# A change to a kernel

A Trainium2 kernel in Tile for eight cores. Each change is traced through the code before it is run; then its result is given, and at the end why.

## The inputs

From the reference program:

~~~python
kernel_name = 'mk_decoder_postln_d1_seqx_r4_0be323'
~~~

The reference program's inputs, by name, type and shape, before any split over the cores:

~~~text
x: bfloat16 [16, 256, 256]
ctx_1024: bfloat16 [16, 256, 256]
L0_attn_A: bfloat16 [256]
L0_attn_B: bfloat16 [256, 256]
L0_attn_W: bfloat16 [256, 256]
L0_attn_b: bfloat16 [256]
L0_xattn_Wq: bfloat16 [256, 256]
L0_xattn_bq: bfloat16 [256]
L0_xattn_Wk: bfloat16 [256, 256]
L0_xattn_bk: bfloat16 [256]
L0_xattn_Wv: bfloat16 [256, 256]
L0_xattn_bv: bfloat16 [256]
L0_xattn_Wo: bfloat16 [256, 256]
L0_xattn_bo: bfloat16 [256]
L0_ffn_router_w1: bfloat16 [256, 128]
L0_ffn_router_w2: bfloat16 [128, 16]
L0_ffn_w1: bfloat16 [16, 256, 512]
L0_ffn_w2: bfloat16 [16, 256, 512]
L0_ffn_w3: bfloat16 [16, 512, 256]
~~~

## The kernel

This version passes the check below.

~~~python
import numpy as np
import ml_dtypes
from contextlib import ExitStack
from types import SimpleNamespace
import concourse.bass as bass
from concourse import mybir
F32 = mybir.dt.float32
BF16 = mybir.dt.bfloat16
I32 = mybir.dt.int32
ACT = mybir.ActivationFunctionType
ALU = mybir.AluOpType
PSUM = bass.MemoryType.PSUM
WIN = 50
QW = 178
NPM = 5
def input_shard_spec():
    ax = ("core_a", "core_b", "hbm")
    return {"x": (ax, None, None), "ctx_1024": (ax, None, None)}
def _consts():
    pos = np.arange(256, dtype=np.float64)
    inv = 1.0 / 10000.0 ** (np.arange(0, 16, 2) / 16.0)
    fr = pos[None, :] * np.concatenate([inv, inv])[:, None]
    sgn = np.where(np.arange(16) < 8, -1.0, 1.0)[:, None]
    cos, sin = np.cos(fr), np.sin(fr) * sgn
    tabq = np.tile(np.concatenate([cos, sin], 0) / 4.0, (4, 1))
    tabkc = np.tile(cos, (8, 1))
    tabks = np.tile(sin, (8, 1))
    k = np.arange(128)[:, None]
    q = np.arange(256)[None, :]
    m0 = (np.abs(q - k) <= WIN).astype(np.float64)
    m1 = (np.abs(q - k - 128) <= WIN).astype(np.float64)
    ex = np.zeros((128, 2, 128))
    for hf in range(2):
        for j in range(4):
            for i in range(32):
                ex[(hf * 4 + j) * 16 + i % 16, hf, j * 32 + i] = 1
    iota = np.tile(np.arange(256)[None, :], (128, 1))
    parts = [np.eye(128), tabq, tabkc, tabks, m0, m1, ex.reshape(128, 256), iota]
    return np.concatenate(parts, 1).astype(ml_dtypes.bfloat16)
def _body(kx, safe):
    with ExitStack() as st:
        tc, nc, ins, out = kx.tc, kx.tc.nc, kx.ins, kx.out
        cb, cf, ti = kx.cb, kx.cf, kx.ti
        PE, DVE, SC, GP = nc.tensor, nc.vector, nc.scalar, nc.gpsimd
        cp = st.enter_context(tc.tile_pool(name="cp", bufs=1))
        wp = st.enter_context(tc.tile_pool(name="wp", bufs=1))
        rp = st.enter_context(tc.tile_pool(name="rp", bufs=2))
        psA = st.enter_context(tc.tile_pool(name="psA", bufs=2, space=PSUM))
        psB = st.enter_context(tc.tile_pool(name="psB", bufs=2, space=PSUM))
        psC = st.enter_context(tc.tile_pool(name="psC", bufs=1, space=PSUM))
        def pA2():
            return psA.tile([128, 1024], F32, tag="A", name="psA2")
        half = []
        def pA(dt=F32):
            if not half:
                t = pA2()
                half.extend([t[:, 512:1024], t[:, 0:512]])
            v = half.pop()
            return v if dt == F32 else v.bitcast(BF16)
        def pB(dt=F32):
            t = psB.tile([128, 512], F32, tag="B", name="psB1")
            return t[:] if dt == F32 else t[:].bitcast(BF16)
        cd = psC.tile([128, 1024], F32, name="cd")
        def pD(dt=F32):
            v = cd[:, 512:1024]
            return v if dt == F32 else v.bitcast(BF16)
        cbt = cp.tile([128, 1920], BF16, name="cbt")
        def shared(tag, nm, kb=4):
            return cp.tile([128, kb * 512], BF16, tag=tag, name=nm)
        s5 = shared("S5", "xcn")
        xn = s5[:, 0:1024].rearrange("p (a b) -> p a b", a=4)
        cn = s5[:, 1024:2048].rearrange("p (a b) -> p a b", a=4)
        wn = {}
        s1 = shared("S1", "wn1")
        s3 = shared("S3", "wn2")
        s2 = shared("S2", "wtr")
        s4 = shared("S4", "xcT")
        s6 = shared("S6", "vaug")
        s7 = shared("S7", "kqcat", 9)
        def part(t, i, a=2):
            return t[:, i * 512:(i + 1) * 512].rearrange("p (a b) -> p a b", a=a)
        for i, n in enumerate(("L0_attn_B", "L0_attn_W", "L0_xattn_Wq", "L0_xattn_Wk")):
            wn[n] = part(s1, i)
        for i, n in enumerate(("L0_xattn_Wv", "L0_xattn_Wo")):
            wn[n] = part(s3, i)
        rows = cp.tile([1, 6, 256], BF16, name="rows")
        cft = cp.tile([128, 130], F32, name="cft")
        tit = cp.tile([16, 256], I32, name="tit")
        rw1 = cp.tile([128, 2, 128], BF16, name="rw1")
        rw2 = cp.tile([128, 16], BF16, name="rw2")
        def wload(eng, n):
            eng.dma_start(out=wn[n], in_=ins[n][:, :].rearrange("(j p) f -> p j f", p=128))
        def xload(b):
            nc.sync.dma_start(out=xn[:, 2 * b:2 * b + 2, :], in_=ins["x"][b].rearrange("(h p) d -> p h d", p=128))
        xload(0)
        nc.scalar.dma_start(out=cbt[:, 0:128], in_=cb[:, 0:128])
        wload(nc.sync, "L0_attn_B")
        nc.scalar.dma_start(out=cn, in_=ins["ctx_1024"][:, :, :].rearrange("b (h p) d -> p (b h) d", p=128))
        for i, n in enumerate(("L0_attn_A", "L0_xattn_bk", "L0_attn_b", "L0_xattn_bq", "L0_xattn_bv", "L0_xattn_bo")):
            nc.gpsimd.dma_start(out=rows[0:1, i, :], in_=ins[n][:].rearrange("(o d) -> o d", o=1))
        wload(nc.sync, "L0_attn_W")
        xload(1)
        wload(nc.scalar, "L0_xattn_Wk")
        wload(nc.sync, "L0_xattn_Wq")
        nc.scalar.dma_start(out=cbt[:, 128:], in_=cb[:, 128:])
        wload(nc.sync, "L0_xattn_Wv")
        nc.sync.dma_start(out=cft[:], in_=cf[:, :])
        wload(nc.sync, "L0_xattn_Wo")
        nc.sync.dma_start(out=rw1[:], in_=ins["L0_ffn_router_w1"][:, :].rearrange("(j p) f -> p j f", p=128))
        nc.sync.dma_start(out=rw2[:], in_=ins["L0_ffn_router_w2"][:, :])
        nc.sync.dma_start(out=tit[:], in_=ti[:, :])
        wg = []
        for g in range(4):
            wt = wp.tile([128, 12288], BF16, name=f"wt{g}")
            v = (wt[:, 0:4096].rearrange("p (e j f) -> p e j f", e=4, j=2),
                 wt[:, 4096:8192].rearrange("p (e j f) -> p e j f", e=4, j=2),
                 wt[:, 8192:12288].rearrange("p (e j f) -> p e j f", e=4, j=4))
            wg.append(v)
            for t, n in zip(v, ("L0_ffn_w1", "L0_ffn_w2", "L0_ffn_w3")):
                nc.sync.dma_start(out=t, in_=ins[n][g * 4:(g + 1) * 4].rearrange("e (j p) f -> p e j f", p=128))
        o = 128
        ident = cbt[:, 0:128]
        tabq = cbt[:, o:o + 256]; o += 256
        tabkc = cbt[:, o:o + 256]; o += 256
        tabks = cbt[:, o:o + 256]; o += 256
        mask = cbt[:, o:o + 512]; o += 512
        expand = cbt[:, o:o + 256]; o += 256
        iota = cbt[:, o:o + 256]
        identf = cft[:, 0:128]
        ones = cp.tile([1, 256], BF16, name="ones")
        DVE.memset(ones[:], 1.0)
        onec = cp.tile([128, 1], BF16, name="onec")
        DVE.memset(onec[:], 1.0)
        mhalf = cp.tile([128, 2], F32, name="mhalf")
        DVE.memset(mhalf[:], -0.5)
        vaug = s6[:].rearrange("p (a h i) -> p a h i", a=4, i=32)
        DVE.memset(s6[:], 1.0)
        rw1f = None
        rw2f = cp.tile([128, 16], F32, name="rw2f")
        pms = []
        for i in range(NPM):
            pm = cp.tile([128, 1336], BF16, name=f"pm{i}")
            pms.append(pm)
            DVE.memset(pm[:], 0.0)
        xT = s4[:, 0:1024].rearrange("p (a b) -> p a b", a=2)
        cT = s4[:, 1024:2048].rearrange("p (a b) -> p a b", a=2)
        def tr_act(src, dst, b, cpy, pool=None):
            p = (pool or pA)(BF16)
            for d in range(2):
                for t in range(2):
                    PE.transpose(p[:, d * 256 + t * 128:d * 256 + (t + 1) * 128], src[:, b * 2 + t, d * 128:(d + 1) * 128], ident)
            cpy(dst[:, :, b * 256:(b + 1) * 256], p[:, 0:512].rearrange("p (d t) -> p d t", d=2))
        def tr_w(n):
            p = pA(BF16)
            for k in range(2):
                for j in range(2):
                    PE.transpose(p[:, k * 256 + j * 128:k * 256 + (j + 1) * 128], wn[n][:, j, k * 128:(k + 1) * 128], ident)
            return p[:, 0:512]
        flat = lambda t: t.rearrange("p a b -> p (a b)")
        BT = part(s2, 0)
        WT = part(s2, 1)
        cols = cp.tile([128, 10], F32, name="cols")
        bperm = cp.tile([1, 16, 32], BF16, name="bperm")
        bks = cp.tile([1, 16, 16], BF16, name="bks")
        def acols():
            pcol = pD()
            PE.matmul(pcol[:, 0:1], rows[:, 0, 0:128], ones[0:1, 0:1], start=True, stop=True)
            PE.matmul(pcol[:, 1:2], rows[:, 0, 128:256], ones[0:1, 0:1], start=True, stop=True)
            DVE.tensor_copy(cols[:, 0:2], pcol[:, 0:2])
        hT = cp.tile([128, 2, 512], BF16, name="hT")
        def ssm(b):
            cs = slice(b * 256, (b + 1) * 256)
            pu = pB()
            for n in range(2):
                for k in range(2):
                    PE.matmul(pu[:, n * 256:(n + 1) * 256], BT[:, k, n * 128:(n + 1) * 128], xT[:, k, cs], start=(k == 0), stop=(k == 1))
            for n in range(2):
                DVE.tensor_tensor_scan(hT[:, n, cs], cols[:, n:n + 1].broadcast_to([128, 256]),
                                       pu[:, n * 256:(n + 1) * 256], 0.0, ALU.mult, ALU.add)
        def rstd_of(mv, nm):
            ve = rp.tile([128, 2], F32, name="ve" + nm, tag="ve")
            r = rp.tile([128, 2], F32, name="rstd" + nm, tag="rstd")
            GP.tensor_scalar(ve[:], mv[:, :, 1], 1e-5, None, ALU.add)
            GP.tensor_tensor(r[:], ve[:], mhalf[:], ALU.pow)
            return r
        x1t = cp.tile([128, 1024], F32, tag="S8", name="x1")
        x1 = x1t[:].rearrange("p (a b) -> p a b", a=4)
        x1T = cp.tile([128, 2, 512], BF16, name="x1T")
        def ln1_a(b):
            py = pB()
            for h in range(2):
                t = 2 * b + h
                pys = py[:, h * 256:(h + 1) * 256]
                PE.matmul(pys, ones[0:1, 0:128], rows[0:1, 2, :], start=(h == 0), stop=False, skip_group_check=True)
                PE.matmul(pys, ident, xn[:, t, :], start=False, stop=False, skip_group_check=True)
            return py
        def ln1_b(b, py):
            mv = rp.tile([128, 2, 2], F32, name="mv1", tag="mv")
            for n in range(2):
                for h in range(2):
                    t = 2 * b + h
                    PE.matmul(py[:, h * 256:(h + 1) * 256], hT[:, n, t * 128:(t + 1) * 128], WT[:, n, :], start=False, stop=(n == 1), skip_group_check=True)
            for h in range(2):
                bs = rp.tile([128, 6], F32, name="bs", tag="bs", bufs=4)
                DVE.bn_stats(bs[:], py[:, h * 256:(h + 1) * 256])
                DVE.bn_aggr(mv[:, h, :], bs[:])
            r = rstd_of(mv, "1")
            for h in range(2):
                DVE.tensor_scalar(x1[:, 2 * b + h, :], py[:, h * 256:(h + 1) * 256], mv[:, h, 0:1], r[:, h:h + 1], ALU.subtract, ALU.mult)
        def ln1_c(b):
            pt = pB()
            for h in range(2):
                for d in range(2):
                    PE.transpose(pt[:, d * 256 + h * 128:d * 256 + (h + 1) * 128], x1[:, 2 * b + h, d * 128:(d + 1) * 128], identf)
            SC.copy(x1T[:, :, b * 256:(b + 1) * 256], pt.rearrange("p (d t) -> p d t", d=2))
        wkA = s2[:, 1024:1536].rearrange("p (k h i) -> p k h i", k=2, i=16)
        wkB = s2[:, 1536:2048].rearrange("p (k h i) -> p k h i", k=2, i=16)
        wq = cp.tile([128, 2, 16, 32], BF16, name="wq")
        wvT = part(s3, 2)
        woT = part(s3, 3)
        kr = cp.tile([128, 2, 512], BF16, name="kr")
        kcat = s7[:, 0:2048].rearrange("p (a b) -> p a b", a=4)
        qcat = s7[:, 2048:4096].rearrange("p (a b) -> p a b", a=4)
        def prep_k():
            hv = lambda i: rows[:, i, :].rearrange("o (h i) -> o h i", i=16)
            GP.tensor_copy(bks[:, :, 0:8], hv(1)[:, :, 8:16])
            GP.tensor_copy(bks[:, :, 8:16], hv(1)[:, :, 0:8])
            GP.tensor_copy(bperm[:, :, 0:16], hv(3))
            GP.tensor_copy(bperm[:, :, 16:24], hv(3)[:, :, 8:16])
            GP.tensor_copy(bperm[:, :, 24:32], hv(3)[:, :, 0:8])
            srcs = [bperm[:].rearrange("o h i -> o (h i)")[:, g * 128:(g + 1) * 128] for g in range(4)]
            srcs += [rows[:, 1, 0:128], rows[:, 1, 128:256]]
            srcs += [bks[:].rearrange("o h i -> o (h i)")[:, g * 128:(g + 1) * 128] for g in range(2)]
            return srcs
        def kqcols(srcs):
            pc = pD()
            for i, s in enumerate(srcs):
                PE.matmul(pc[:, i:i + 1], s, ones[0:1, 0:1], start=True, stop=True)
            DVE.tensor_copy(cols[:, 2:10], pc[:, 0:8])
        def prep_wk():
            pv = tr_w("L0_xattn_Wk").rearrange("p (k h i) -> p k h i", k=2, i=16)
            SC.copy(wkA, pv)
            SC.copy(wkB[:, :, :, 0:8], pv[:, :, :, 8:16])
            SC.copy(wkB[:, :, :, 8:16], pv[:, :, :, 0:8])
        def prep_q():
            pv = tr_w("L0_xattn_Wq").rearrange("p (k h i) -> p k h i", k=2, i=16)
            SC.copy(wq[:, :, :, 0:16], pv)
            SC.copy(wq[:, :, :, 16:24], pv[:, :, :, 8:16])
            SC.copy(wq[:, :, :, 24:32], pv[:, :, :, 0:8])
        def kproj(b):
            pK = pB if b else pA
            cs = slice(b * 256, (b + 1) * 256)
            for m in range(2):
                p = pK()
                for i, wk in enumerate((wkA, wkB)):
                    for k in range(2):
                        PE.matmul(p[:, i * 256:(i + 1) * 256], wk[:, k].rearrange("p h i -> p (h i)")[:, m * 128:(m + 1) * 128], cT[:, k, cs], start=(k == 0), stop=(k == 1))
                t1 = rp.tile([128, 256], BF16, name="t1", tag="t1")
                t2 = rp.tile([128, 256], BF16, name="t2", tag="t2")
                DVE.scalar_tensor_tensor(t1[:], p[:, 0:256], cols[:, 6 + m:7 + m], tabkc, ALU.add, ALU.mult)
                DVE.scalar_tensor_tensor(t2[:], p[:, 256:512], cols[:, 8 + m:9 + m], tabks, ALU.add, ALU.mult)
                DVE.tensor_tensor(kr[:, m, cs], t1[:], t2[:], ALU.add)
        def kexp(b):
            pK = pB if b else pA
            cs = slice(b * 256, (b + 1) * 256)
            for gg in range(2):
                p = pK()
                for i in range(2):
                    PE.matmul(p[:, i * 256:(i + 1) * 256], expand[:, i * 128:(i + 1) * 128], kr[:, gg, cs], start=True, stop=True)
                SC.copy(kcat[:, gg * 2:gg * 2 + 2, cs], p.rearrange("p (g t) -> p g t", g=2))
        def vproj(b):
            p = pB() if b else pA()
            for h in range(2):
                t = 2 * b + h
                ps = p[:, h * 256:(h + 1) * 256]
                for k in range(2):
                    PE.matmul(ps, cT[:, k, t * 128:(t + 1) * 128], wvT[:, k, :], start=(k == 0), stop=False)
                PE.matmul(ps, ones[0:1, 0:128], rows[0:1, 4, :], start=False, stop=True)
            for h in range(2):
                SC.copy(vaug[:, 2 * b + h, :, 0:16], p[:, h * 256:(h + 1) * 256].rearrange("p (h i) -> p h i", i=16))
        def qproj(b):
            cs = slice(b * 256, (b + 1) * 256)
            for gg in range(2):
                p = pB()
                for i in range(2):
                    g = gg * 2 + i
                    for k in range(2):
                        PE.matmul(p[:, i * 256:(i + 1) * 256], wq[:, k, g * 4:(g + 1) * 4, :].rearrange("p h i -> p (h i)"), x1T[:, k, cs], start=(k == 0), stop=(k == 1))
                for i in range(2):
                    g = gg * 2 + i
                    DVE.scalar_tensor_tensor(qcat[:, g, cs], p[:, i * 256:(i + 1) * 256], cols[:, 2 + g:3 + g], tabq, ALU.add, ALU.mult)
        attnT = cp.tile([128, 2, 512], BF16, name="attnT")
        pmi = [0]
        mband = bass.AP(tensor=mask.tensor, offset=mask.offset, ap=[mask.ap[0], [0, 2], [334, 2], [1, QW]])
        sums = cp.tile([128, 4, 16], F32, name="sums")
        if safe:
            mbias = cp.tile([128, 512], F32, name="mbias")
            DVE.tensor_scalar(mbias[:], mask, -1.0, 1e9, ALU.add, ALU.mult)
        def safe_pm(b, i):
            pm = pms[pmi[0] % NPM]
            pmi[0] += 1
            c = b * 256
            for u in range(2):
                j = (i % 2) * 2 + u
                r = slice(32 * j, 32 * j + 32)
                for qt in range(2):
                    S = pA()
                    PE.matmul(S[:, 0:256], qcat[r, i // 2, c + qt * 128:c + (qt + 1) * 128], kcat[r, i // 2, c:c + 256], start=True, stop=True)
                    sm = rp.tile([128, 256], F32, name="sm", tag="th", bufs=1)
                    mx = rp.tile([128, 1], F32, name="mx", tag="mx")
                    e = rp.tile([128, 256], BF16, name="e", tag="t1")
                    DVE.tensor_tensor(sm[:], S[:, 0:256], mbias[:, qt * 256:(qt + 1) * 256], ALU.add)
                    DVE.tensor_reduce(mx[:], sm[:], mybir.AxisListType.X, ALU.max)
                    DVE.tensor_scalar(mx[:], mx[:], -1.0, None, ALU.mult)
                    SC.activation(e[:], sm[:], ACT.Exp, bias=mx[:, 0:1])
                    pt = pA(BF16)
                    for kt in range(2):
                        PE.transpose(pt[:, kt * 128:(kt + 1) * 128], e[:, kt * 128:(kt + 1) * 128], ident)
                    DVE.tensor_copy(pm[:, u * 668:u * 668 + 512].rearrange("p (k x) -> p k x", k=2)[:, :, qt * 128:(qt + 1) * 128],
                                    pt[:, 0:256].rearrange("p (k x) -> p k x", k=2))
            return pm
        def attn(b):
            c = b * 256
            pvs = [pB(), pB()] if b else [cd[:, 0:512], cd[:, 512:1024]]
            blk = lambda t, w: t.rearrange("p (k w) -> p k w", w=w)[:, :, 0:QW]
            def scores(i):
                sc = pA2()[:]
                for kt in range(2):
                    for u in range(2):
                        j = (i % 2) * 2 + u
                        r = slice(32 * j, 32 * j + 32)
                        PE.matmul(sc[:, u * 512 + kt * 256:u * 512 + kt * 256 + QW], kcat[r, i // 2, c + kt * 128:c + (kt + 1) * 128],
                                  qcat[r, i // 2, c + 78 * kt:c + 78 * kt + QW], start=True, stop=True)
                return sc
            def softm(sc):
                pm = pms[pmi[0] % NPM]
                pmi[0] += 1
                v = blk(pm[:], 334)
                SC.activation(v, blk(sc, 256), ACT.Exp)
                v4 = v.rearrange("p (u k) w -> p u k w", u=2)
                DVE.tensor_tensor(v4, v4, mband, ALU.mult)
                return pm
            def pv(i, pm):
                for u in range(2):
                    h = i * 2 + u
                    for qt in range(2):
                        for kt in range(2):
                            o_ = u * 668 + kt * 256 + qt * 128
                            PE.matmul(pvs[qt][:, h * 32:h * 32 + 17], pm[:, o_:o_ + 128],
                                      vaug[:, b * 2 + kt, h, 0:17], start=(kt == 0), stop=(kt == 1))
            pl = []
            for i in range(8):
                pl.append(safe_pm(b, i) if safe else softm(scores(i)))
                if i >= 2:
                    pv(i - 2, pl[i - 2])
            pv(6, pl[6])
            pv(7, pl[7])
            p = pD(BF16) if b else cd[:, 0:512].bitcast(BF16)
            for qt in range(2):
                rec = rp.tile([128, 16], F32, name="rec", tag="rec")
                at = rp.tile([128, 256], BF16, name="at", tag="at")
                v = pvs[qt].rearrange("p (h w) -> p h w", w=32)
                if not safe:
                    SC.copy(sums[:, b * 2 + qt, :], v[:, :, 16])
                DVE.reciprocal(rec[:], v[:, :, 16])
                DVE.tensor_tensor(at[:].rearrange("p (h w) -> p h w", w=16), v[:, :, 0:16],
                                  rec[:].rearrange("p (h o) -> p h o", o=1).broadcast_to([128, 16, 16]), ALU.mult)
                for d in range(2):
                    PE.transpose(p[:, d * 256 + qt * 128:d * 256 + (qt + 1) * 128], at[:, d * 128:(d + 1) * 128], ident)
            SC.copy(attnT[:, :, c:c + 256], p[:, 0:512].rearrange("p (d t) -> p d t", d=2))
        x2 = cp.tile([128, 4, 256], F32, name="x2")
        x2b = cp.tile([128, 4, 256], BF16, name="x2b")
        def post(b):
            x2p = rp.tile([128, 2, 256], F32, name="x2p", tag="x2p")
            mv = rp.tile([128, 2, 2], F32, name="mv2", tag="mv")
            p = pD()
            for h in range(2):
                t = 2 * b + h
                ps = p[:, h * 256:(h + 1) * 256]
                for d in range(2):
                    PE.matmul(ps, attnT[:, d, t * 128:(t + 1) * 128], woT[:, d, :], start=(d == 0), stop=False)
                PE.matmul(ps, ones[0:1, 0:128], rows[0:1, 5, :], start=False, stop=True)
            for h in range(2):
                t = 2 * b + h
                DVE.tensor_tensor(x2p[:, h, :], p[:, h * 256:(h + 1) * 256], x1[:, t, :], ALU.add)
                bs = rp.tile([128, 6], F32, name="bs", tag="bs", bufs=4)
                DVE.bn_stats(bs[:], x2p[:, h, :])
                DVE.bn_aggr(mv[:, h, :], bs[:])
            r = rstd_of(mv, "2")
            for h in range(2):
                t = 2 * b + h
                DVE.tensor_scalar(x2[:, t, :], x2p[:, h, :], mv[:, h, 0:1], r[:, h:h + 1], ALU.subtract, ALU.mult)
                GP.tensor_copy(x2b[:, t, :], x2[:, t, :])
            pt = pD()
            for h in range(2):
                for d in range(2):
                    PE.transpose(pt[:, d * 256 + h * 128:d * 256 + (h + 1) * 128], x2[:, 2 * b + h, d * 128:(d + 1) * 128], identf)
            hi = rp.tile([128, 512], BF16, name="hi", tag="hi")
            lo = rp.tile([128, 512], BF16, name="lo", tag="lo")
            SC.copy(hi[:], pt)
            DVE.tensor_tensor(lo[:], pt, hi[:], ALU.subtract)
            return hi, lo
        def router(b, hi, lo):
            ph = pD()
            for i, t in enumerate((hi, lo)):
                for k in range(2):
                    PE.matmul(ph[:, 0:256], rw1[:, k, :], t[:, k * 256:(k + 1) * 256], start=(i == 0 and k == 0), stop=(i == 1 and k == 1))
            th = rp.tile([128, 256], F32, name="th", tag="th", bufs=1)
            sh = rp.tile([128, 256], F32, name="sh", tag="sh", bufs=1)
            SC.activation(th[:], ph[:, 0:256], ACT.Tanh, scale=0.5)
            DVE.scalar_tensor_tensor(sh[:], th[:], 1.0, ph[:, 0:256], ALU.add, ALU.mult)
            pl = pD()
            PE.matmul(pl[0:16, 0:256], rw2f[:], sh[:], start=True, stop=True)
            lv = rp.tile([16, 320], F32, name="lv", tag="lv")
            lw = rp.tile([16, 256], F32, name="lw", tag="lw")
            DVE.scalar_tensor_tensor(lv[:, 0:256].bitcast(I32), pl[0:16, 0:256].bitcast(I32), -256, tit[:], ALU.bitwise_and, ALU.bitwise_or)
            nm = rp.tile([16, 1], F32, name="nm", tag="nm")
            cur = lv[:, 0:256]
            for r in range(8):
                v = lv[:, 256 + 8 * r:264 + 8 * r]
                DVE.max(v, cur)
                if r == 0:
                    GP.tensor_scalar(nm[:], lv[:, 256:257], -1.0, None, ALU.mult)
                if r < 7:
                    DVE.match_replace(lw[:], v, cur, -3.0e38)
                    cur = lw[:]
            return lv, nm
        def route(b, lv, nm):
            ez = rp.tile([16, 320], F32, name="ez", tag="ez")
            Z = rp.tile([16, 2], F32, name="Z", tag="Z")
            SC.activation(ez[:], lv[:], ACT.Exp, bias=nm[:, 0:1])
            ii = rp.tile([16, 64], I32, name="ii", tag="ii")
            idx = rp.tile([16, 64], BF16, name="idx", tag="idx")
            DVE.tensor_scalar(ii[:], lv[:, 256:320].bitcast(I32), 255, None, ALU.bitwise_and)
            DVE.tensor_copy(idx[:], ii[:])
            DVE.tensor_reduce(Z[:, 0:1], ez[:, 0:256], mybir.AxisListType.X, ALU.add)
            DVE.tensor_reduce(Z[:, 1:2], ez[:, 256:320], mybir.AxisListType.X, ALU.add)
            S2 = rp.tile([16, 1], F32, name="S2", tag="S2")
            DVE.scalar_tensor_tensor(S2[:], Z[:, 0:1], 1e-9, Z[:, 1:2], ALU.mult, ALU.add)
            DVE.reciprocal(S2[:], S2[:])
            wv = rp.tile([16, 64], BF16, name="wv", tag="wv")
            DVE.tensor_scalar(wv[:], ez[:, 256:320], S2[:, 0:1], None, ALU.mult)
            return idx, wv
        XTs, PTs = [], []
        Zl = []
        def gather(b, idx, wv):
            XT = shared("S1" if b == 0 else "S3", f"XT{b}")[:].rearrange("p (d e c) -> p d e c", d=2, e=16)
            PTt = cp.tile([128, 1024], F32, tag="S8", name="PT1")[:].bitcast(BF16) if b else shared("S4", "PT0")[:]
            PT = PTt.rearrange("p (e c) -> p e c", e=8)
            P = shared("S5", f"P{b}")[:].rearrange("p (d e c) -> p d e c", d=2, e=16)
            ib = rp.tile([128, 2, 512], BF16, name="ib", tag="ib", bufs=1)
            for eg in range(2):
                pi = pD()
                for e in range(8):
                    ee = eg * 8 + e
                    PE.matmul(pi[:, e * 64:(e + 1) * 64], ident[0:16, ee:ee + 1].broadcast_to([16, 128]), idx[:], start=True, stop=True)
                SC.copy(ib[:, eg, :], pi)
                for hf in range(2):
                    DVE.tensor_scalar(P[:, hf, eg * 8:(eg + 1) * 8, :].rearrange("p e c -> p (e c)"), ib[:, eg, :], cft[:, 128 + hf:129 + hf], None, ALU.is_equal)
                for dt in range(2):
                    pg = pB()
                    for hf in range(2):
                        PE.matmul(pg, x2b[:, b * 2 + hf, dt * 128:(dt + 1) * 128],
                                  P[:, hf, eg * 8:(eg + 1) * 8, :].rearrange("p e c -> p (e c)"), start=(hf == 0), stop=(hf == 1))
                    dst = XT[:, dt, eg * 8:(eg + 1) * 8, :].rearrange("p e c -> p (e c)")
                    (SC.copy if dt == 0 else DVE.tensor_copy)(dst, pg)
            pc = pD()
            for i, t in enumerate((idx, wv)):
                for par in range(2):
                    PE.matmul(pc[par * 64:(par + 1) * 64, i * 8:(i + 1) * 8], t[:], ident[0:16, par:16:2], start=True, stop=True)
            wc = rp.tile([128, 16], F32, name="wc", tag="wc")
            DVE.tensor_copy(wc[:], pc[:, 0:16])
            for p_ in range(8):
                DVE.tensor_scalar(PT[:, p_, :], iota, wc[:, p_:p_ + 1], wc[:, 8 + p_:9 + p_], ALU.is_equal, ALU.mult)
            XTs.append(XT)
            PTs.append(PT)
        def ffn(b):
            XT, PT = XTs[b], PTs[b]
            acc = cd[:, 0:512]
            Zt = shared("S6", f"Z{b}")[:].rearrange("p (e c) -> p e c", e=8)
            def combine(p_):
                for hf in range(2):
                    PE.matmul(acc[:, hf * 256:(hf + 1) * 256], PT[:, p_, hf * 128:(hf + 1) * 128], Zt[:, p_],
                              start=(p_ == 0 and hf == 0), stop=(p_ == 7), skip_group_check=True)
            for p_ in range(8):
                w1, w2, w3 = wg[p_ // 2]
                pa = pA2()
                pg, pv = pa[:, 0:512], pa[:, 512:1024]
                for w, pp in ((w1, pg), (w2, pv)):
                    for i in range(2):
                        e = 2 * p_ + i
                        for ft in range(4):
                            for dt in range(2):
                                PE.matmul(pp[:, i * 256 + ft * 64:i * 256 + (ft + 1) * 64], w[:, e % 4, dt, ft * 128:(ft + 1) * 128], XT[:, dt, e, :],
                                          start=(dt == 0), stop=(dt == 1))
                sg = rp.tile([128, 512], BF16, name="sg", tag="sg", bufs=3)
                SC.activation(sg[:], pg, ACT.Silu)
                hh = rp.tile([128, 8, 64], BF16, name="hh", tag="hh", bufs=3)
                DVE.tensor_tensor(hh[:].rearrange("p a b -> p (a b)"), pv, sg[:], ALU.mult)
                py = pB()
                for ft in range(4):
                    for i in range(2):
                        e = 2 * p_ + i
                        PE.matmul(py[i * 64:(i + 1) * 64, 0:256], hh[:, i * 4 + ft, :], w3[:, e % 4, ft, :], start=(ft == 0), stop=(ft == 3))
                (SC.copy if p_ % 2 else DVE.tensor_copy)(Zt[:, p_], py[:, 0:256])
                if p_ > 1:
                    combine(p_ - 2)
            combine(6)
            combine(7)
            return acc
        def tail(b, acc):
            chk = b == 0 and not safe
            W = 514 if chk else 512
            fin = cp.tile([128, W], BF16, name=f"fin{b}")
            if chk:
                ok = rp.tile([128, 64], F32, name="ok", tag="ok")
                okc = rp.tile([128, 1], F32, name="okc", tag="okc")
                sf = sums[:].rearrange("p a b -> p (a b)")
                DVE.tensor_scalar(ok[:], sf, 1e30, None, ALU.is_lt)
                DVE.scalar_tensor_tensor(ok[:], sf, 1e-25, ok[:], ALU.is_gt, ALU.mult)
                DVE.tensor_reduce(okc[:], ok[:], mybir.AxisListType.X, ALU.min)
                DVE.tensor_copy(fin[:, 512:514], okc[:, 0:1].broadcast_to([128, 2]))
            x3p = rp.tile([128, 2, 256], F32, name="x3p", tag="x2p")
            mv = rp.tile([128, 2, 2], F32, name="mv3", tag="mv")
            for h in range(2):
                DVE.tensor_tensor(x3p[:, h, :], acc[:, h * 256:(h + 1) * 256], x2[:, 2 * b + h, :], ALU.add)
                bs = rp.tile([128, 6], F32, name="bs", tag="bs", bufs=4)
                DVE.bn_stats(bs[:], x3p[:, h, :])
                DVE.bn_aggr(mv[:, h, :], bs[:])
            r = rstd_of(mv, "3")
            for h in range(2):
                DVE.tensor_scalar(fin[:, h * 256:(h + 1) * 256], x3p[:, h, :], mv[:, h, 0:1], r[:, h:h + 1], ALU.subtract, ALU.mult)
            evt = shared("S7", "every0", 9) if b == 0 else wp.tile([128, 12288], BF16, tag="wt0", name="every1")
            ev = evt[:, 0:8 * W].rearrange("p (r f) -> p r f", r=8)
            with tc.collective(replica_groups=[list(range(8))], shared_outs=[ev], sems=1) as cc:
                (recv,) = cc.sems
                cc.remote_dma_broadcast_einops(ev, fin[:], remote_sem=recv, repeat="R p f -> S p R f")
                cc.wait_inc(recv, 16, acquire=[ev])
            for h, eng in ((0, nc.sync), (1, nc.scalar)):
                eng.dma_start(out=out[:, :, :].rearrange("(r b) (h p) d -> b h p r d", r=8, p=128)[b, h],
                              in_=ev[:, :, h * 256:(h + 1) * 256])
            if chk:
                okr = rp.tile([128, 1], BF16, name="okr", tag="okr")
                DVE.tensor_reduce(okr[:], ev[:, :, 512], mybir.AxisListType.X, ALU.min)
                po = pD()
                PE.matmul(po[0:1, 0:1], okr[:], onec[:], start=True, stop=True)
                DVE.tensor_copy(kx.okn[:], po[0:1, 0:1])
        with tc.manual_schedule(engines={mybir.EngineType.PE}):
            tr_act(xn, xT, 0, DVE.tensor_copy)
            DVE.tensor_copy(flat(BT), tr_w("L0_attn_B"))
            acols()
            ssm(0)
            SC.copy(flat(WT), tr_w("L0_attn_W"))
            tr_act(cn, cT, 0, SC.copy)
            srcs = prep_k()
            prep_wk()
            py = ln1_a(0)
            prep_q()
            ln1_b(0, py)
            kqcols(srcs)
            kproj(0)
            tr_act(xn, xT, 1, DVE.tensor_copy)
            SC.copy(flat(wvT), tr_w("L0_xattn_Wv"))
            vproj(0)
            kexp(0)
            ssm(1)
            ln1_c(0)
            qproj(0)
        attn(0)
        SC.copy(flat(woT), tr_w("L0_xattn_Wo"))
        GP.tensor_scalar(rw2f[:], rw2[:], 0.5, None, ALU.mult)
        hl = post(0)
        rt = router(0, *hl)
        ln1_b(1, ln1_a(1))
        ln1_c(1)
        tr_act(cn, cT, 1, SC.copy, pB)
        kproj(1)
        kexp(1)
        vproj(1)
        qproj(1)
        attn(1)
        iw = route(0, *rt)
        gather(0, *iw)
        hl = post(1)
        rt = router(1, *hl)
        acc = ffn(0)
        iw = route(1, *rt)
        gather(1, *iw)
        tail(0, acc)
        acc = ffn(1)
        tail(1, acc)
def kernel(tc, ins, outs):
    nc = tc.nc
    cb_np = _consts()
    cb = nc.inline_tensor(cb_np, name="cb")
    cf_np = np.zeros((128, 130), np.float32)
    cf_np[:, :128] = np.eye(128)
    cf_np[:, 128] = np.arange(128)
    cf_np[:, 129] = np.arange(128) + 128
    cf = nc.inline_tensor(cf_np, name="cf")
    ti = nc.inline_tensor(np.tile(np.arange(256, dtype=np.int32)[None, :], (16, 1)), name="ti")
    kx = SimpleNamespace(tc=tc, ins=ins, out=outs[0], cb=cb, cf=cf, ti=ti)
    with tc.tile_pool(name="gp", bufs=1) as gp:
        kx.okn = gp.tile([1, 1], I32, name="okn")
        _body(kx, False)
        n = nc.values_load(kx.okn[:], min_val=0, max_val=128)
        with tc.If(n < 128, preferred_fallthrough_block=False):
            _body(kx, True)
~~~

## The check

Each version is built for the chip and then run in the instruction-level simulator with its race detector on. The run must end, and the outputs must be finite and agree with the reference within bounds. A version can fail by a data race, a semaphore race, a deadlock, NaN or inf, wrong values, a read of memory that it has not written, or a refusal by the build. The simulator fills memory that was never written with NaN and refuses most reads of bytes that still belong to an earlier tile. Tile gives a tile its slot at its first write; tiles of one tag take their slots in the order in which the code first writes them, while other ready work may be reordered; a deadlock over slots is found when the kernel is built.

## Change 1, to the kernel above

~~~diff
--- before.py
+++ after.py
@@ -127,6 +127,11 @@
         expand = cbt[:, o:o + 256]; o += 256
         iota = cbt[:, o:o + 256]
         identf = cft[:, 0:128]
+        wz = cp.tile([128, 512], BF16, name="wz")
+        DVE.memset(wz[:], 0.0)
+        def warm(n):
+            for _ in range(n):
+                PE.matmul(cd[:, 0:512], wz[:, 0:128], wz[:], start=True, stop=True)
         ones = cp.tile([1, 256], BF16, name="ones")
         DVE.memset(ones[:], 1.0)
         onec = cp.tile([128, 1], BF16, name="onec")
@@ -134,14 +139,14 @@
         mhalf = cp.tile([128, 2], F32, name="mhalf")
         DVE.memset(mhalf[:], -0.5)
         vaug = s6[:].rearrange("p (a h i) -> p a h i", a=4, i=32)
-        DVE.memset(s6[:], 1.0)
+        DVE.memset(vaug[:, :, :, 16:17], 1.0)
         rw1f = None
         rw2f = cp.tile([128, 16], F32, name="rw2f")
         pms = []
         for i in range(NPM):
             pm = cp.tile([128, 1336], BF16, name=f"pm{i}")
             pms.append(pm)
-            DVE.memset(pm[:], 0.0)
+            DVE.memset(pm[:].rearrange("p (u x) -> p u x", u=2)[:, :, QW:334], 0.0)
         xT = s4[:, 0:1024].rearrange("p (a b) -> p a b", a=2)
         cT = s4[:, 1024:2048].rearrange("p (a b) -> p a b", a=2)
         def tr_act(src, dst, b, cpy, pool=None):
@@ -546,26 +551,30 @@
                 PE.matmul(po[0:1, 0:1], okr[:], onec[:], start=True, stop=True)
                 DVE.tensor_copy(kx.okn[:], po[0:1, 0:1])
         with tc.manual_schedule(engines={mybir.EngineType.PE}):
+            warm(5)
             tr_act(xn, xT, 0, DVE.tensor_copy)
+            warm(2)
             DVE.tensor_copy(flat(BT), tr_w("L0_attn_B"))
             acols()
             ssm(0)
             SC.copy(flat(WT), tr_w("L0_attn_W"))
             tr_act(cn, cT, 0, SC.copy)
+            py = ln1_a(0)
             srcs = prep_k()
             prep_wk()
-            py = ln1_a(0)
             prep_q()
+            SC.copy(flat(wvT), tr_w("L0_xattn_Wv"))
             ln1_b(0, py)
             kqcols(srcs)
             kproj(0)
+            vproj(0)
             tr_act(xn, xT, 1, DVE.tensor_copy)
-            SC.copy(flat(wvT), tr_w("L0_xattn_Wv"))
-            vproj(0)
             kexp(0)
+            warm(2)
+            ln1_c(0)
+            warm(2)
+            qproj(0)
             ssm(1)
-            ln1_c(0)
-            qproj(0)
         attn(0)
         SC.copy(flat(woT), tr_w("L0_xattn_Wo"))
         GP.tensor_scalar(rw2f[:], rw2[:], 0.5, None, ALU.mult)
~~~

### Trace

1. The diff, hunk by hunk.
   - Setup: new SBUF tile `wz` (pool `cp`, [128, 512] BF16, own tag), zeroed on VectorE. `warm(n)` issues n matmuls into `cd[:, 0:512]`, the first bank of `cd`.
   - `s6` memset: only column 16 of each 32-wide head in `vaug`.
   - `pm` memset: only columns 178..333 of each 668-wide half.
   - Schedule: `warm(5)`, `warm(2)`, `warm(2)`, `warm(2)`. `ln1_a(0)` now precedes `prep_k`, the `wvT` copy precedes `ln1_b(0)`, `vproj(0)` precedes `tr_act(xn, xT, 1)`, and `ssm(1)` follows `qproj(0)`. Tags A and B are touched.

2. Operands of `warm`. `wz[:, 0:128]` is a 128x128 stationary operand and `wz[:]` a 128x512 moving one. The output is 512 fp32, one 2 KiB bank, which is the Trainium skill's limit on its PSUM page. `DVE.memset(wz[:], 0.0)` writes every byte before the first matmul in code, and Tile orders the pair across engines. The operands are legal and written.

3. Does `warm` damage anything held in `cd`? `acols` and `kqcols` use `pD()`, which is `cd[:, 512:1024]`, the other bank. The PSUM page says `first_mm` clears only the bank holding the output, so bits in the second bank survive. The first real use of `cd[:, 0:512]` is `pvs[0]` in `attn(0)`, after all eleven warm matmuls in the manually ordered PE stream. That use starts with `start=(kt == 0)`, and its group closes at kt=1 before the next column group opens. No engine reads the warm output, and VectorE's reads of `cols` data sit in a different bank. This closes.

4. Are the `vaug` bytes that get read all written? `pv` reads `vaug[:, b * 2 + kt, h, 0:17]`. `vproj` writes `vaug[:, 2 * b + h, :, 0:16]` for h=0,1, so a = 0,1 for b=0 and 2,3 for b=1. The memset covers column 16 for all four a and all sixteen heads. Columns 17..31 are never read; later `Zt` takes tag S6 under its own tile and writes all of `Zt[:, p_]` for each p_ before `combine(p_)`. All 17 columns have a writer.

5. Does `pm` have a hole? `pv` reads 128 columns from `u * 668 + kt * 256 + qt * 128`. For u=0 the starts are 0, 128, 256 and 384, so 0..511 is read; for u=1, 668..1179.
   `softm` writes `blk(pm[:], 334)`: blocks k=0..3 at 0, 334, 668 and 1002, each 178 wide. That is 0..177 and 334..511, then 668..845 and 1002..1179.
   The new memset writes u*668+178 to u*668+333: 178..333 and 846..1001. The union is exactly 0..511 and 668..1179. Columns 512..667 and 1180..1335 are unread.

6. Does the gap stay zero when a buffer is reused? With `NPM = 5`, i=0 and i=5 share pm0. Both write the same 178-wide blocks, `mband` is applied only on `v4`, and nothing touches 178..333. For b=1 the counter continues at 8, with the same geometry. In the safe body, `safe_pm` writes u*668 + kt*256 + qt*128 for both qt and both k, all of 0..511, so it needs no zero. Sound.

7. Tag B with the moved `ln1_a(0)`. First writes on B are now `ssm(0)` pu (slot 0), `py` (slot 1), `ln1_c(0)` pt (slot 0, after the scans read pu), `qproj` p (slot 1, after `x1` is written from py), `qproj` p (slot 0, after the `x1T` copy), `ssm(1)` pu (slot 1, after VectorE reads qproj's first p). Each wait is on a consumer whose PE inputs come earlier. No cycle.
   Does anything clear `py`'s bank between `ln1_a` and `ln1_b`? `prep_wk`, `prep_q` and `wvT` use `pA`, other banks. The open partial survives.

8. Tag A, half by half: xT0, BT (tile 0); WT, cT0 (1); Wk, Wq (2); Wv, kproj m=0 (3); kproj m=1, vproj (4); tr_act x1, kexp gg=0 (5); kexp gg=1 (6, second half kept for woT). Tile 2 waits for the xT0 and BT copies; tile 3 for WT and cT0; tile 4 for the Wk and Wq copies; tile 5 for Wv's copy and kproj m=0's VectorE reads; tile 6 for kproj m=1 and vproj's copies. All of these depend only on earlier PE work. There are thirteen halves, and tile 6's spare half goes to `tr_w("L0_xattn_Wo")` as before the diff.

9. Data order of moved calls. `vproj(0)` reads `wvT`, copied before `ln1_b(0)` in code, and `cT` batch 0. `kexp(0)` reads `kr` from `kproj(0)`. `qproj(0)` reads `x1T` from `ln1_c(0)` just before, plus `cols[:, 2:6]` from `kqcols`. `ssm(1)` reads xT batch 1 and precedes `ln1_b(1)`. `prep_k` precedes `kqcols`. Nothing is read before its writer.

10. Space, since `wz` adds 1024 bytes per partition. Each slot is padded to 32 bytes. `wp` is 4 x 24576 = 98304. `cp` with `wz`, first body: shared tags and S7 33792, S8 4096, cbt 3840, five pm 13440, the rest 27168, giving 82336. `rp`: 31104. With `okn` 32 the total is 211776, against about 208 KiB (212992). It fits by about 1.2 KiB.
    The safe body runs after the first pools close. It adds `mbias` 2048 and `mx` 64, and drops `ok`, `okc`, `okr` (640) and 32 of `fin0`: 213216, over by 224. That sum counts `sums` (256), which the safe body never writes or reads; a tile takes its slot at its first write, so it needs none: 212960, 32 bytes under. Unpadded sums are lower still. The margin rests on the skill's "≈208 KiB" and on how the padding is applied, which the code does not print. This stays open, leaning to a fit.

11. Weighing. The narrowed `pm` memset is the riskiest read; the union in step 5 closes it, with `blk(pm[:], 334)` meeting `[:, :, QW:334]` exactly. Slot orders, banks and writers hold. The one live doubt is a build refusal for SBUF space in the safe body, where the padded count lands within 32 bytes of the limit. The forecast is a pass, with refusal by the build as the main alternative.

Verdict before the run: it passes the check (chance of passing: 77 in 100).

### Result

The version was refused by the build.

~~~text
ValueError: Not enough space for pool "rp" with 29.8125 kb per partition, max_allocated=0 in MemoryType.SB. There was 29.4375 kb per partition left
Pool allocated at kernel.py:54
~~~

## Trying a fix

The message asks 29.8125 kb (30528 bytes) for pool `rp` and finds 29.4375 kb (30144): 384 bytes short. Step 10's first-body `rp` of 31104, plus 64 for `mx`, less 640 for `ok`, `okc` and `okr`, is exactly 30528, so the safe body is refused. Its padded total of 213216 is already 224 over 212992; the other 160 bytes are likely reserved elsewhere. Step 10 named this place but leaned to a fit. The line that set it off is `wz = cp.tile([128, 512], BF16, name="wz")`, 1024 bytes in `cp`; without it 640 bytes were free. A repair must free at least 384 bytes and keep the warm matmuls. `fin1` is also 1024 bytes and is first written in `tail(1, acc)`, long after the last `warm`, so both can share one slot.

~~~diff
--- before.py
+++ after.py
@@ -128,5 +128,5 @@
         iota = cbt[:, o:o + 256]
         identf = cft[:, 0:128]
-        wz = cp.tile([128, 512], BF16, name="wz")
+        wz = cp.tile([128, 512], BF16, tag="fin1", name="wz")
         DVE.memset(wz[:], 0.0)
         def warm(n):
@@ -517,5 +517,5 @@
             chk = b == 0 and not safe
             W = 514 if chk else 512
-            fin = cp.tile([128, W], BF16, name=f"fin{b}")
+            fin = cp.tile([128, W], BF16, tag=f"fin{b}", name=f"fin{b}")
             if chk:
                 ok = rp.tile([128, 64], F32, name="ok", tag="ok")
~~~

Sharing the slot takes all 1024 bytes of `wz` out of both bodies, so the safe body returns to 640 bytes free. `fin1` gains one wait, on the warm matmuls, which end before `attn(0)` and need nothing from `tail`, so no cycle forms. `fin0` keeps its own slot. The remaining risk is a fault in the memsets or the reordered schedule that the refusal hid; steps 5 to 9 hold against that. A pass is likely. Chance of passing: 86 in 100.

The patched version passed the check.

The run confirms that both bodies fit once `wz` and `fin1` share a slot; it does not show what the other 160 bytes are, and the patched version was not run on a chip. The patch cures the fault and keeps every warm matmul; `fin1` merely waits for them. The forecast's "steps 5 to 9 hold" is too wide: in the safe body `S = pA()`, not `tr_w("L0_xattn_Wo")`, takes the spare half.

## Why change 1 failed

The rule is the message's own: a pool must fit in what the earlier pools left of a partition, and each body is held to it by itself. The SBUF page of the Trainium skill puts the usable room at about 208 KiB. Before the change no `wz` stood beside `mbias`, so the safe body fitted. The first body is not the one refused: its 211776 lies under even the limit that the 160 unexplained bytes imply, 212832.

On a chip. The build refuses this version, so no program exists and nothing reaches a chip.

The trace in hindsight. Step 10 went wrong. It reached 213216, "over by 224", then subtracted 256 because `sums` "needs none", and ended "32 bytes under". That treated first-write slot assignment as the rule by which a pool is sized, which nothing printed states. Whether the builder counts `sums` the runs do not settle: 160 bytes stay unexplained with it and 416 without.

It also added "Unpadded sums are lower still", although SBUF tiles are padded and the padded `rp` figure is the one that the build used. Finally it set a 32-byte margin against a limit given only as "≈208 KiB". A margin that thin, in a body with `mbias` beyond the first body's tiles, made refusal the stronger forecast; step 11 kept a pass.

The counts for `cp`, `wp` and `rp` recount correctly, and the closings on `pm`, `vaug` and the PSUM tags agree with the code, except step 8's last sentence, which holds for the first body alone and plays no part in the refusal. The patched version keeps the narrowed memsets and the new order of calls, and it passed.

To carry over. When a change adds an SBUF tile to a body that is built in two variants, add up the larger variant with padding and every declared tile counted, and treat a margin of tens of bytes against an approximate limit as a likely refusal.
